# A change to a kernel

A Trainium2 kernel in raw Bass. Each change is traced through the code before it is run; then its result is given, and at the end why.

## The inputs

From the reference program:

~~~python
kernel_name = 'mk_gnn_resnorm_d2_gnn_r8_7e2000'
~~~

The reference program's inputs, by name, type and shape:

~~~text
x: float32 [12500, 256]
src: int32 [200000]
dst: int32 [200000]
edge_attr_4: float32 [200000, 4]
edge_attr_8: float32 [200000, 8]
L0_gnn_W: float32 [256, 256]
L0_gnn_att_src: float32 [4, 64]
L0_gnn_att_dst: float32 [4, 64]
L0_gnn_bias: float32 [256]
L0_gnn_skip_W: float32 [256, 256]
L1_gnn_w1_s: float32 [64, 64]
L1_gnn_w1_v: float32 [64, 64]
L1_gnn_wsc_s: float32 [64, 64]
L1_gnn_wsc_v: float32 [64, 64]
L1_gnn_w2_s: float32 [128, 64]
L1_gnn_w2_v: float32 [128, 64]
L1_gnn_fc_w1: float32 [8, 64]
L1_gnn_fc_w2: float32 [64, 64]
L1_gnn_fc_w3: float32 [64, 256]
L1_gnn_g_s: float32 [64]
L1_gnn_g_v: float32 [64]
~~~

## The kernel

This version passes the check below. Parts that the changes do not touch are left out, as marked.

~~~python
from contextlib import ExitStack
import numpy as np
import concourse.bass as bass
from concourse import mybir
F32 = mybir.dt.float32
BF16 = mybir.dt.bfloat16
I32 = mybir.dt.int32
ALU = mybir.AluOpType
ACT = mybir.ActivationFunctionType
AX = mybir.AxisListType
RMAX = bass.bass_isa.ReduceOp.max
ds = bass.ds
P = 128
NO_NODE = 1 << 20
GROUP = 4
PAIR = 2
CHUNK = 7
TURN = 4
# ... lines 19 to 23 left out
def wait(eng, s, value):
    if not (isinstance(value, int) and value <= 0):
        eng.wait_ge(s, value)
# ... lines 27 to 30 left out
def landed(g, slot, dmas=1):
    return dmas * (16 // TURN * g + 16 - 16 // TURN * slot)
def steps(eng, n, lead, tail, step):
    first, last = 2 * TURN, (n - lead) // TURN * TURN
    for g in range(-lead, first):
        step(g, g % TURN, lambda v: 0 <= v < n)
    with eng.Fori(first // TURN, last // TURN) as i:
        for slot in range(TURN):
            step(i * TURN + slot, slot, lambda v: True)
    for g in range(last, n + tail):
        step(g, g % TURN, lambda v: 0 <= v < n)
def kernel_body(nc, x, xT, edges_sd, window_ends, ea8, ea4, W, WT, att_src, att_dst, bias, skip_W,
                                w1_s, w1_v, wsc_s, wsc_v, w2_s, w2_v, fc_w1, fc_w2, fc_w3, g_s, g_v, out,
                                n_nodes, n_edges):
    NB, NP, EW, T = sizes(n_nodes, n_edges)
    D = x.shape[1]
    H, C = att_src.shape
    MUL = w1_s.shape[0]
    NBAS = fc_w1.shape[0]
    HW = D + H
    WR = D + 4
    OR = D + 1
    NG, NU, NC = T // GROUP, T // PAIR, T // P
    NQ = -(-NC // 4)
    SLOPE, EPS = 0.2, 1e-5
    S8, S64 = float(1 / np.sqrt(float(NBAS))), float(1 / np.sqrt(float(MUL)))
    INV_SQRT3 = 0.5773502691896258
    assert NP <= 1 << 16 and D == 256 and H * C == D and MUL == C == 64 and NBAS == 8 and NB <= P and D == 4 * MUL
    def dram(name, shape, dt):
        return nc.dram_tensor(name, shape, dt).ap()
# ... lines 61 to 67 stand in the diff
    with ExitStack() as ctx:
        def sb(name, shape, dt=F32):
            return ctx.enter_context(nc.sbuf_tensor(name, shape, dt))
        def sem(name):
            return ctx.enter_context(nc.semaphore(name))
        def sems(prefix, names):
            return [sem(f"{prefix}_{n}") for n in names.split()]
# ... lines 75 to 81 stand in the diff
        rank_i = sb("rank_i", [P, 1], I32)
# ... lines 83 to 89 stand in the diff
        rows = sb("rows", [33, T], I32)
        block_row, window_row = rows[0:1, :], rows[32:33, :]
        amax = sb("amax", [P, 2 * H])
        gmax = sb("gmax", [P, 2 * H])
        spread = sb("spread", [1, 2])
        wide = sb("wide", [1, 1], I32)
        BIG = NB * 3 * D // 2
        big = sb("big", [P, BIG])
        ACC = BIG - NB * HW
        TABLES = 2 * EW + 2 * T + 4 * NC * P
# ... lines 100 to 102 left out
        tables = big[:, ACC:]
# ... lines 104 to 106 left out
        def cut_of(name, where, limit, n, at=None):
            at = used.get(name, 0) if at is None else at
# ... lines 109 to 111 left out
        def cut(n, new_stage=False):
            return cut_of("arena", arena, ARENA, n, 0 if new_stage else None)
# ... lines 114 to 117 left out
        ends = tables[0:NB, 0:2 * EW].rearrange("p (s w) -> p s w", s=2)
        iota_t = tables[:, 2 * EW:2 * EW + T]
        stepm = tables[0:NB, 2 * EW + T:2 * EW + 2 * T]
# ... lines 121 to 127 stand in the diff
        cnt = cut_a(8)
        two = cut_a(33)
        b128 = cut_a(NC)
        tile_col = cut_a(NC)
        wcol = cut_a(NC).bitcast(I32)
# ... lines 133 to 148 left out
        sh = cut(TURN * GROUP * 4).rearrange("p (s k d) -> p s k d", s=TURN, k=GROUP)
# ... lines 150 to 177 left out
        b_x1T = cut_b(2 * 2 * P).rearrange("p (s k n) -> p s k n", s=2, k=2)
        b_r = cut_b(2 * D).rearrange("p (s d) -> p s d", s=2)
        stat = sb("stat", [P, TURN, 6])
# ... lines 181 to 198 stand in the diff
        d_o = cut(TURN * D).rearrange("p (s d) -> p s d", s=TURN)
        d_q = cut(TURN * D).rearrange("p (s d) -> p s d", s=TURN)
        d_z = cut(TURN * D).rearrange("p (s d) -> p s d", s=TURN)
        d_out = cut(TURN * D).rearrange("p (s d) -> p s d", s=TURN)
        d_n = sb("d_n", [P, TURN, 8])
        (s_iota, s_zeroed, s_const, s_watt_in, s_w, s_scaled, s_ends, s_tab, s_tabp, s_win, s_watt, s_hwatt) = sems(
            "s", "iota zeroed const watt_in w scaled ends tab tabp win watt hwatt")
        s_flag, s_mcol, s_mrow, s_mps, s_mc, s_mdone = sems("m", "flag col row ps c done")
        s_xin = sems("s_xin", "0 1")
        s_zero = sem("s_zero")
        s_hst = sems("s_hst", "0 1")
        s_hps, s_hev, s_sdin, s_sdf, s_sdst, s_sdp, s_sdT, s_amax, s_gmax, s_lg, s_self, s_acc0, s_dl = sems(
            "s", "hps hev sdin sdf sdst sdp sdT amax gmax lg self acc0 dl")
        (s_idx, s_oh, s_otp, s_ots, s_ad, s_z, s_p, s_msg, s_agg, s_acc, s_f1, s_t1, s_h1, s_f2, s_t2, s_h2, s_f3,
         s_wev) = sems("a", "idx oh otp ots ad z p msg agg acc f1 t1 h1 f2 t2 h2 f3 wev")
        slots = "0 1 2 3"
        s_hg, s_otst, s_ea, s_sh, s_wst = (sems(f"a_{n}", slots) for n in ("hg", "otst", "ea", "sh", "wst"))
        (s_rden, s_bt, s_bsum, s_bskip, s_bv, s_bm, s_be, s_belu, s_bs, s_bmv, s_brstd, s_bx1, s_bxp, s_bxT, s_by,
# ... lines 217 to 236 stand in the diff
        def one(v, i):
            return v[ds(i, 1)].rearrange("o p d -> (o p) d")
        def when_wide(eng):
# ... lines 240 to 246 left out
        def _(sp):
            loads = [0]
            def load(to, what, done=s_w):
                sp.dma_start(to, what).then_inc(done, 16)
                loads[0] += 1
# ... lines 252 to 256 left out
            for h in range(H):
                at = h % 2 * C
                load(att[at:at + C, h // 2, h:h + 1], att_src[h].rearrange("(c o) -> c o", o=1), s_watt_in)
                load(att[at:at + C, h // 2, H + h:H + h + 1], att_dst[h].rearrange("(c o) -> c o", o=1), s_watt_in)
            def load_x(c, s, before):
                wait(sp, s_hps, before)
                sp.dma_start(x_in[:, s, :, :], xv[:, :, ds(c * (CHUNK * P), CHUNK * P)]).then_inc(s_xin[s], 16)
# ... lines 264 to 266 left out
            load(brow[:, :], bias.rearrange("(o n) -> o n", o=1))
            for m, s_part, v_part in ((0, w1_s, w1_v), (1, wsc_s, wsc_v)):
                load(wm[0:MUL, 0, m, 0:MUL], s_part)
                load(wm[MUL:P, 0, m, MUL:P], v_part)
                load(wm[0:MUL, 1, m, 0:MUL], v_part)
# ... lines 272 to 277 stand in the diff
                for to, of in ((0, 0), (1, 2), (2, 1), (3, 3)):
                    load(fc3[i * MUL:(i + 1) * MUL, to * MUL:(to + 1) * MUL], fc_w3[:, of * MUL:(of + 1) * MUL])
            load(gfull[:, 0:MUL], g_s.rearrange("(o n) -> o n", o=1).to_broadcast([P, MUL]))
            for d in range(1, 4):
                load(gfull[:, MUL * d:MUL * (d + 1)], g_v.rearrange("(o n) -> o n", o=1).to_broadcast([P, MUL]))
            assert loads[0] == N_W_ATT + N_W
# ... lines 284 to 291 stand in the diff
            def step_a(g, s, there):
                e = (s + 3) % TURN
                if there(g + 3):
                    wait(sp, s_f1, g)
                    sp.dma_start(eat[0:2 * NBAS, e, :], one(ea8, g + 3)).then_inc(s_ea[e], 16)
                if there(g):
# ... lines 298 to 301 left out
                    sp.dma_start(sh[:, s, :, :], ea4[:, ds(g * GROUP, GROUP), :]).then_inc(s_sh[s], 16)
# ... lines 303 to 319 left out
            def step_b(b, s, there):
                n = (s + 3) % TURN
                if there(b + 3):
# ... lines 323 to 328 left out
                    sp.dma_start(b_xT[:, n, :, :], xv[:, :, ds((b + 3) * P, P)]).then_inc(s_bin[n], 16)
# ... lines 330 to 336 left out
            sp.wait_ge(s_blo, NB)
            wv = w_tab.rearrange("(w p) d -> w p d", p=P)
            def step_c(u, s, there):
# ... lines 340 to 356 stand in the diff
            pb = [q[0:NP, :].rearrange("(b p) d -> b p d", p=P) for q in part]
            def step_d(b, s, there):
                if there(b + 4):
# ... lines 360 to 370 left out
        def _(pool):
# ... lines 372 to 385 left out
            if NB * HW > TABLES:
                g.memset(tables[:, TABLES:], 0.0).then_inc(s_acc0, 1)
# ... lines 388 to 394 left out
            with pool.Fori(1, NCH // 2) as i:
                for s in range(2):
                    store_h(i * 2 + s, s)
# ... lines 398 to 406 stand in the diff
                with pool.Fori(0, T) as t:
                    wait_apart(pool, s_mcol, t + 1)
                    pool.indirect_dma_start(m_row, None, h_tab, bass.IndirectOffsetOnAxis(ap=m_idx[:, 0:1], axis=0)
# ... lines 410 to 420 left out
            def step_b(b, s, there):
                n = (s + 2) % TURN
                if there(b + 2):
                    hs = b_h[:, n, :]
                    hs4 = hs.rearrange("p (h c) -> p h c", h=H)
                    wait_apart(pool, s_bin[n], landed(b + 2, n, 3))
                    g.tensor_tensor(hs4, hs4, pself[:, ds(b + 2, 1), :].rearrange("p o (h c) -> p (o h) c", c=1
                                                                                  ).to_broadcast([P, H, C]),
                                    ALU.mult).then_inc(s_bt, 1)
# ... lines 430 to 438 left out
            def step_c(u, s, there):
# ... lines 440 to 465 left out
        def _(act):
# ... lines 467 to 496 left out
            def step_a(g, s, there):
# ... lines 498 to 525 left out
                if there(g + 1):
# ... lines 527 to 529 left out
                    a.copy(ots[:, n, :, :], otp).then_inc(s_ots, 1)
            steps(act, NG, 3, 3, step_a)
            def step_b(b, s, there):
# ... lines 533 to 540 left out
                if there(b - 2):
# ... lines 542 to 544 left out
                    a.copy(b_x1[:, o, D:].rearrange("p (j u) -> p j u", j=2), maps[:, :, 1, :]).then_inc(s_bout, 1)
                if there(b - 1):
                    wait(act, s_bxp, b)
                    wait(act, s_by, b - 2)
                    a.copy(b_x1T[:, m % 2, :, :], PS[:, 2, 0:256].rearrange("p (k n) -> p k n", k=2)).then_inc(s_bxT, 1)
                if there(b - 2):
                    wait(act, s_br, b - 1)
                    a.copy(y3[:, ds(b - 2, 1), 1, :].rearrange("p o d -> p (o d)"), b_r[:, s % 2, :]).then_inc(s_bmid, 1)
# ... lines 553 to 555 left out
                act.wait_ge(s_bst[s], 16 * len(range(s, NB, TURN)))
            def step_c(u, s, there):
                o = (s - 3) % TURN
# ... lines 559 to 585 stand in the diff
                if there(b + 1):
                    wait(act, s_do, b + 2)
                    wait(act, s_dms, b - 2)
                    a.activation(d_q[:, n, 0:MUL], d_o[:, n, 0:MUL], ACT.Square, scale=float(1 / np.sqrt(MUL)),
# ... lines 590 to 594 left out
        def _(pe):
            mm = nc.tensor.matmul
            pe.wait_ge(s_const, 1)
            pe.wait_ge(s_tab, TAB_WINDOWS)
            mm(PS[0:NB, 7, 64:65], upper[0:NB, 0:NB], cnt[0:NB, 3:4], start=True, stop=True).then_inc(s_tabp, 1)
# ... lines 600 to 603 left out
            for c in range(-(-T // 512)):
                e = min(T, (c + 1) * 512)
                last = mm(PS[0:33, c, 0:e - c * 512], two[0:NB, :], stepm[:, c * 512:e], start=True, stop=True)
            last.then_inc(s_tabp, 1)
            pe.wait_ge(s_watt_in, 16 * N_W_ATT)
            for k in range(2):
                for m in range(2):
                    last = mm(PS[:, 6, k * 2 * H:(k + 1) * 2 * H], WTs[:, m, k * P:(k + 1) * P], att[:, m, :],
                              start=(m == 0), stop=(m == 1))
            last.then_inc(s_watt, 1)
            pe.wait_ge(s_hwatt, 1)
            pe.wait_ge(s_win, 1)
            def node_maps(c, s, arrived):
                pe.wait_ge(s_xin[s], arrived)
                for k in range(CHUNK):
                    wait(pe, s_hev, 2 * (CHUNK * (c - 1) + k + 1))
                    for j in range(2):
                        last = mm(PS[:, k, 0:D + 2 * H], x_in[:, s, j, k * P:(k + 1) * P], Wx[:, j, :],
# ... lines 622 to 630 left out
            for q in range(NQ):
# ... lines 632 to 634 left out
                for w, z in enumerate((sd_f[:, :, 0, :], sd_f[:, :, 1, :])):
                    for c in range(4 * q, min(4 * q + 4, NC)):
                        last = nc.tensor.transpose(PS[:, 2 * w + q % 2, c % 4 * P:(c % 4 + 1) * P], z[:, c, :],
# ... lines 638 to 641 left out
            with when_wide(pe):
                with pe.Fori(0, T) as t:
# ... lines 644 to 646 left out
                    for h in range(H):
                        last = nc.tensor.transpose(PS[:, 0, h * P:(h + 1) * P],
# ... lines 649 to 652 left out
            def step_a(g, s, there):
                n, m, p, o = (s + 1) % TURN, (s - 1) % TURN, (s - 2) % TURN, (s - 3) % TURN
                def third_layer():
                    wait(pe, s_h2, g - 2)
                    wait(pe, s_wev, 6 * (g - 3))
                    for k in range(2):
                        for i in range(2):
                            last = mm(PS[:, 4 + i, k * D:(k + 1) * D],
# ... lines 661 to 687 left out
                if there(g):
                    wait(pe, s_ots, g + 1)
                    wait(pe, s_z, 5 * (g - 1) + 1)
                    for k in range(GROUP):
                        last = mm(PS[:, 1, k * 6 * H:(k + 1) * 6 * H], ots[:, s, k, :],
                                  ac3[:, ds(b[k], 1), :, :].rearrange("p o i j -> p (o i j)"), start=True, stop=True)
                    last.then_inc(s_ad, 1)
                if there(g + 1):
                    wait(pe, s_oh, g + 2)
                    wait(pe, s_ots, g + 1)
                    for k in range(GROUP):
                        last = nc.tensor.transpose(otp[:, k, :], oh[:, n, k, :].bitcast(BF16)[:, 1::2], ident_b[:, :])
                    last.then_inc(s_otp, 1)
# ... lines 701 to 703 left out
            def step_b(b, s, there):
                m, n = (s - 1) % TURN, (s + 2) % TURN
                if there(b - 2):
# ... lines 707 to 709 left out
                    for j in range(2):
                        last = mm(PS[:, 3 + n % 2, j * D:(j + 1) * D], b_x1T[:, n % 2, j, :],
                                  wm[:, j, :, :].rearrange("p m u -> p (m u)"), start=True, stop=True)
                    last.then_inc(s_by, 1)
                if there(b + 2):
                    wait(pe, s_bin[n], landed(b + 2, n, 3))
# ... lines 716 to 718 left out
                    mm(PS[:, n % 2, 0:D], ones[0:1, :], brow[:, :], start=False, stop=True).then_inc(s_bskip, 1)
                if there(b - 1):
                    wait(pe, s_bx1, 2 * b)
                    wait(pe, s_bxT, b - 1)
                    for j in range(2):
                        last = nc.tensor.transpose(PS[:, 2, j * P:(j + 1) * P], b_x1[:, m, j * P:(j + 1) * P], ident[:, :])
                    last.then_inc(s_bxp, 1)
# ... lines 726 to 766 stand in the diff
                            last = mm(PS[:, Y_BANK[n % 2], k * D:(k + 1) * D], c_ot[:, n // 2, n % 2 * PAIR + k, :],
# ... lines 768 to 783 stand in the diff
                if there(b + 3):
                    wait(pe, s_din[n], landed(b + 3, n, GROUP))
                    wait(pe, s_do, b)
                    for k in range(GROUP):
                        last = mm(PS[:, n, 0:OR], ident[:, :], d_p[:, n, k, :], start=(k == 0), stop=(k == GROUP - 1))
                    last.then_inc(s_dsum, 1)
            steps(pe, NB, 3, 0, step_d)
        @block.vector
        def _(dve):
            v = nc.vector
            v.memset(att[:, :, :], 0.0)
            v.memset(wm[:, :, :, :], 0.0)
# ... lines 796 to 802 stand in the diff
            v.tensor_scalar(ident_b[:, :], iota_n[:, :], part_no[:, 0:1], None, ALU.is_equal)
            v.tensor_copy(rank_b[:, :], rank)
            v.tensor_scalar(rank_top[:, :], rank, 2.5, None, ALU.mult)
# ... lines 806 to 831 left out
            v.tensor_scalar(wcol[:, :], tile_col[:, :], float(EW - 1), None, ALU.min).then_inc(s_win, 1)
            dve.wait_ge(s_win, 1)
            v.memset(tables[:, 0:2 * EW + 2 * T], 0.0).then_inc(s_acc0, 1)
            dve.wait_ge(s_w, 16 * N_W)
            v.tensor_scalar(wm[:, :, :, :], wm[:, :, :, :], S64, None, ALU.mult)
            v.tensor_scalar(fc3[:, :], fc3[:, :], S64 / 2, None, ALU.mult)
            v.tensor_scalar(fc2[:, :], fc2[:, :], S64 / 2, None, ALU.mult)
            v.tensor_scalar(fc1[:, :], fc1[:, :], S8, None, ALU.mult)
            v.tensor_scalar(w2m[MUL:P, 0, :], w2m[MUL:P, 0, :], INV_SQRT3, None, ALU.mult).then_inc(s_scaled, 1)
            dve.wait_ge(s_sdin, 16 * NC)
            v.tensor_copy(sd_f[:, :, 0, :], sd_in[:, :, 0, :])
# ... lines 843 to 854 stand in the diff
                lg[0] += 1
                ins.then_inc(s_lg, 1)
                dve.wait_ge(s_lg, lg[0])
            def leaky(to, z):
                return v.scalar_tensor_tensor(to, z, SLOPE, z, ALU.mult, ALU.max)
# ... lines 860 to 868 left out
            v.tensor_scalar(wide[:, :], spread[:, 0:1], RANGE, None, ALU.is_gt).then_inc(s_flag, 1)
# ... lines 870 to 874 left out
            with when_wide(dve):
                dve.wait_ge(s_dl, NQ)
                v.tensor_copy(top, a_src).then_inc(s_mdone, 1)
                with dve.Fori(0, T) as t:
                    b = dve.value_load(block_row[:, ds(t, 1)], min_val=0, max_val=NB - 1)
                    dve.wait_ge(s_mps, t + 1)
                    v.tensor_scalar(m_out, PS[:, 1, 0:P], part_no[:, 0:1], -HUGE, ALU.not_equal, ALU.mult).then_inc(s_mc, 1)
# ... lines 882 to 891 left out
                dve.wait_ge(s_mdone, T + 1)
# ... lines 893 to 901 left out
            link_lg(v.tensor_tensor(lt[:, :, 0:H], lt[:, :, 0:H], top, ALU.subtract))
            assert lg[0] == LG_SELF
            dve.wait_ge(s_dl, NQ)
            v.tensor_scalar(valid[:, :], dloc[:, :], 0.0, None, ALU.is_ge).then_inc(s_dl, 1)
            dve.wait_ge(s_dl, NQ + 1)
# ... lines 907 to 913 stand in the diff
                    return v.scalar_tensor_tensor(to, t, 1.0, z, ALU.add, ALU.mult)
                def message(k):
                    x = hg[:, o, k, 0:D].rearrange("p (h c) -> p h c", h=H)
                    v.tensor_tensor(x, x, hg[:, o, k, D:HW].rearrange("p (h o) -> p h o", o=1).to_broadcast([P, H, C]),
                                    ALU.mult).then_inc(s_msg, 1)
                def add_up(k):
# ... lines 920 to 923 left out
                    v.tensor_tensor(x, x, PS[:, 2 + k % 2, 0:HW], ALU.add).then_inc(s_acc, 1)
# ... lines 925 to 930 left out
                if there(g - 1):
                    wait(dve, s_ad, g)
                    v.tensor_reduce(ad[:, m % 2, :, :],
                                    PS[:, 1, 0:GROUP * 6 * H].rearrange("p (k i j) -> p k j i", k=GROUP, i=3),
                                    AX.X, ALU.add).then_inc(s_z, 1)
# ... lines 936 to 939 left out
                if there(g - 1):
                    wait(dve, s_hg[m], landed(g - 1, m, GROUP))
                    wait(dve, s_z, 5 * g - 4)
                    v.tensor_tensor(za[:, m % 2, :, :], hg[:, m, :, D:HW], ad[:, m % 2, :, 0:H], ALU.add).then_inc(s_z, 1)
# ... lines 944 to 987 left out
            def step_b(b, s, there):
# ... lines 989 to 999 left out
                if there(b + 1):
                    wait(dve, s_bsum, b + 2)
                    wait(dve, s_bskip, b + 2)
                    v.tensor_tensor(b_v[:, n, :], b_h[:, n, :], PS[:, n % 2, 0:D], ALU.add).then_inc(s_bv, 1)
# ... lines 1004 to 1007 left out
                if there(b - 1):
                    wait(dve, s_brstd, b)
                    wait(dve, s_bst[m], landed(b - 5, m) if there(b - 5) else 0)
                    normalized(b_x1[:, m, 0:MUL], b_v[:, m, 0:MUL], m).then_inc(s_bx1, 1)
# ... lines 1012 to 1014 left out
                if there(b - 1):
                    normalized(b_x1[:, m, MUL:D].rearrange("p (d u) -> p d u", d=3),
                               b_v[:, m, MUL:D].rearrange("p (u d) -> p d u", d=3), m).then_inc(s_bx1, 1)
# ... lines 1018 to 1020 left out
                if there(b - 3):
                    wait(dve, s_bmid, b - 2)
                    v.tensor_tensor(y3[:, ds(b - 3, 1), 2, :].rearrange("p o d -> p (o d)"), b_r[:, (s + 1) % 2, :],
                                    y3[:, ds(b - 3, 1), 1, :].rearrange("p o d -> p (o d)"), ALU.subtract).then_inc(s_blo, 1)
                if there(b - 2):
                    maps = PS[:, 3 + s % 2, :].rearrange("p (j m u) -> p j m u", j=2, m=2)
                    wait(dve, s_bout, b - 1)
                    v.tensor_tensor(b_r[:, s % 2, :].rearrange("p (j u) -> p j u", j=2), maps[:, :, 0, :],
                                    y3[:, ds(b - 2, 1), 0, :].rearrange("p o (j u) -> p (o j) u", j=2), ALU.subtract
# ... lines 1030 to 1080 stand in the diff
                    wait(dve, s_drs, b)
                    v.scalar_tensor_tensor(d_z[:, m, 0:MUL], d_o[:, m, 0:MUL], d_n[:, m, 4:5], gfull[:, 0:MUL],
                                           ALU.mult, ALU.mult).then_inc(s_dn, 1)
                    v.scalar_tensor_tensor(d_z[:, m, MUL:D], d_o[:, m, MUL:D], d_n[:, m, 5:6], gfull[:, MUL:D],
                                           ALU.mult, ALU.mult).then_inc(s_dn, 1)
                if there(b + 1):
                    wait(dve, s_ddn, b + 2)
                    wait(dve, s_dx[n], landed(b + 1, n))
                    v.scalar_tensor_tensor(d_o[:, n, :], PS[:, n, 0:D], d_n[:, n, 1:2], d_x[:, n, D:], ALU.mult,
                                           ALU.add).then_inc(s_do, 1)
                if there(b):
                    wait(dve, s_dsq, b + 1)
                    v.tensor_scalar(d_n[:, s, 2:4], d_n[:, s, 6:8], EPS, None, ALU.add).then_inc(s_dms, 1)
                if there(b - 1):
                    wait(dve, s_dn, 2 * b)
                    v.tensor_tensor(d_z[:, m, :], d_z[:, m, :], d_x[:, m, 0:D], ALU.add).then_inc(s_dz, 1)
# ... lines 1097 to 1100 left out
                if there(b - 2):
                    wait(dve, s_drstd, b - 1)
                    wait(dve, s_dst[n2], landed(b - 6, n2) if there(b - 6) else 0)
                    normalized(d_out[:, n2, 0:MUL], d_z[:, n2, 0:MUL], n2).then_inc(s_dout, 1)
# ... lines 1105 to 1107 left out
                if there(b - 2):
                    normalized(d_out[:, n2, MUL:D].rearrange("p (u d) -> p d u", d=3),
                               d_z[:, n2, MUL:D].rearrange("p (d u) -> p d u", d=3), n2).then_inc(s_dout, 1)
# ... lines 1111 to 1154 left out
~~~

## The check

Each version is built for the chip and then run in the instruction-level simulator with its race detector on. The run must end, and the outputs must be finite and agree with the reference within bounds. A version can fail by a data race, a semaphore race, a deadlock, NaN or inf, wrong values, a read of memory that it has not written, or a refusal by the build. The simulator fills memory that was never written with NaN and refuses most reads of bytes that still belong to an earlier tile.

## Change 1, to the kernel above

~~~diff
--- before.py
+++ after.py
@@ -61,7 +61,7 @@
     h_tab = dram("h_tab", [NP, HW], F32)
     w_tab = dram("w_tab", [T * P, WR], F32)
     ot_tab = dram("ot_tab", [NG, P, GROUP * P], BF16)
-    src_tab = dram("src_tab", [T, 2, P], BF16)
+    src_tab = dram("src_tab", [T, P], F32)
     x1_tab = dram("x1_tab", [NP, 2 * D], F32)
     ZERO = -(-(NP + P) // (NG * 32))
     part = [dram(f"part{k}", [NG * 32 * ZERO, OR], F32) for k in range(GROUP)]
@@ -75,7 +75,6 @@
         PS = ctx.enter_context(nc.psum_tensor("PS", [P, 8, 512], F32))
         ident = sb("ident", [P, P])
         ident_b = sb("ident_b", [P, P], BF16)
-        ones_b = sb("ones_b", [2, P], BF16)
         part_no = sb("part_no", [P, 1])
         trash = sb("trash", [P, 1])
         half = sb("half", [P, 2])
@@ -83,7 +82,7 @@
         rank = rank_i[:, :].bitcast(F32)
         rank_b = sb("rank_b", [P, 1], BF16)
         rank_top = sb("rank_top", [P, 1])
-        w2m = sb("w2m", [P, 2, MUL])
+        w2m = sb("w2m", [P, 3, MUL])
         gfull = sb("gfull", [P, D])
         srcF = sb("srcF", [P, T])
         valid = sb("valid", [P, T], BF16)
@@ -121,7 +120,6 @@
         at = 2 * EW + 2 * T
         sd_in = tables[:, at:at + 2 * NC * P].bitcast(I32).rearrange("p (c w e) -> p c w e", c=NC, w=2)
         sd_f = tables[:, at + 2 * NC * P:at + 4 * NC * P].rearrange("p (c w e) -> p c w e", c=NC, w=2)
-        sd_parts = tables[:, at:at + NC * P].bitcast(BF16).rearrange("p (c w e) -> p c w e", c=NC, w=2)
         x_in = cut_a(4 * CHUNK * P, True).rearrange("p (s k n) -> p s k n", s=2, k=2)
         h_out = cut_a(2 * CHUNK * HW).rearrange("p (s k d) -> p s k d", s=2, k=CHUNK)
         bounds = cut_a(2)
@@ -181,18 +179,24 @@
         mv = sb("mv", [P, TURN, 4])
         wt = cut(TURN * PAIR * WR, True).rearrange("p (s k d) -> p s k d", s=TURN, k=PAIR)
         c_ot = cut(2 * GROUP * P // 2).bitcast(BF16).rearrange("p (s k e) -> p s k e", s=2, k=GROUP)
-        c_parts = cut(2 * GROUP * P // 2).bitcast(BF16).rearrange("p (s e) -> p s e", s=2)[0:2, :, :]
-        mid = cut(2 * PAIR * 2 * D).rearrange("p (s k c u) -> p s k c u", s=2, k=PAIR, c=8)
-        midT = cut(PAIR * 4 * P).rearrange("p (k c e) -> p k c e", k=PAIR, c=4)
-        oT_sb = cut(4 * P).rearrange("p (j e) -> p j e", j=4)
+        mid = cut(2 * PAIR * 6 * MUL).rearrange("p (s k c u) -> p s k c u", s=2, k=PAIR, c=6)
+        midT = cut(PAIR * 3 * P).rearrange("p (k c e) -> p k c e", k=PAIR, c=3)
+        oT_sb = cut(5 * P).rearrange("p (j e) -> p j e", j=5)
+        o_sb = cut(PAIR * D).rearrange("p (k d) -> p k d", k=PAIR)
         same = cut(TURN * PAIR * P).rearrange("p (s k e) -> p s k e", s=TURN, k=PAIR)
         o_cmb = cut(TURN * PAIR * OR).rearrange("p (s k d) -> p s k d", s=TURN, k=PAIR)
         evs = cut(PAIR * 3 * MUL).rearrange("p (k d u) -> p k d u", k=PAIR, d=3)
+        turned = cut(PAIR * 3 * MUL).rearrange("p (k d u) -> p k d u", k=PAIR, d=3)
         evt = cut(PAIR * MUL).rearrange("p (k u) -> p k u", k=PAIR)
         c_d = sb("c_d", [P, TURN, PAIR])
         c_idx = sb("c_idx", [P, TURN, PAIR], I32)
-        Y_BANK, T_BANK, SR_BANK, OT_BANK, O_BANK, CNT_BANK = (0, 1), (2, 3), 4, 5, 6, 7
-        counts = PS[:, CNT_BANK, 0:PAIR * 2].rearrange("p (k c) -> p k c", k=PAIR)
+        c_sh = sb("c_sh", [P, TURN, PAIR, 3])
+        Y_BANK, T_BANK, O_BANK, OT_BANK, SUM_BANK = (0, 1), (2, 3), 4, (5, 6), 7
+        oT = PS[:, 5:7, :].rearrange("p b n -> p (b n)")[:, 0:5 * P].rearrange("p (j e) -> p j e", j=5)
+        OT_S, OT_A, OT_D = 4, 0, (1, 3, 2)
+        o_s = PS[:, T_BANK[1], 3 * P:4 * P]
+        o_v = PS[:, O_BANK, :].rearrange("p (j k u) -> p k j u", j=4, k=PAIR)
+        counts = PS[:, OT_BANK[1], 2 * P:2 * P + PAIR * 2].rearrange("p (k c) -> p k c", k=PAIR)
         c_num = sb("c_num", [P, TURN, PAIR, 2])
         d_p = cut(TURN * GROUP * OR, True).rearrange("p (s k d) -> p s k d", s=TURN, k=GROUP)
         d_x = cut(TURN * 2 * D).rearrange("p (s d) -> p s d", s=TURN)
@@ -217,20 +221,21 @@
          s_bout, s_br, s_bmid, s_blo) = sems(
             "b", "rden t sum skip v m e elu s mv rstd x1 xp xT y out r mid lo")
         s_bin, s_bst = sems("b_in", slots), sems("b_st", slots)
-        (s_cy, s_csr, s_csame, s_cix, s_cpr, s_cmid, s_ccnt, s_cnum, s_cmt, s_cmT, s_coT, s_coTsb, s_co, s_ccmb) = sems(
-            "c", "y sr same ix pr mid cnt num mt mT oT oTsb o cmb")
-        s_cw, s_cin, s_add = (sems(f"c_{n}", slots) for n in ("w", "in", "add"))
+        (s_cy, s_csh, s_csame, s_cix, s_cpr, s_cmid, s_ccnt, s_cnum, s_cmt, s_cmT, s_coT, s_coTsb, s_co, s_cos, s_cov, s_cturn, s_csum, s_ccmb) = sems(
+            "c", "y sh same ix pr mid cnt num mt mT oT oTsb o os ov turn sum cmb")
+        s_cw, s_add = sems("c_w", slots), sems("c_add", slots)
+        s_cin, s_cpa = sems("c_in", "0 1"), sems("c_pa", "0 1")
         (s_dsum, s_ddeg, s_ddn, s_do, s_dsq, s_dms, s_drs, s_dn, s_dz, s_dmv, s_drstd, s_dout) = sems(
             "d", "sum deg dn o sq ms rs n z mv rstd out")
         s_din, s_dx, s_dst = sems("d_in", slots), sems("d_x", slots), sems("d_st", slots)
         block = ctx.enter_context(nc.Block())
         TAB_WINDOWS, TAB_STEPS = 5, 8
-        SD_PARTS = 3
+        SD_PARTS = 1
         LG_PARTS, LG_SELF = 10, 13
         HUGE, RANGE = 1e30, 60.0
         IN_RANGE = "both rows are clamped to their range where they are built"
         N_W_ATT = 2 + 2 * H
-        N_W = 2 + 8 + 2 + 2 * 6 + 4
+        N_W = 2 + 8 + 3 + 2 * 6 + 4
         NCH = NB // CHUNK
         xv = xT.rearrange("(k p) n -> p k n", p=P)
         x1b = x1_tab.rearrange("(b p) d -> b p d", p=P)
@@ -272,6 +277,7 @@
                 load(wm[MUL:P, 1, m, MUL:P], v_part)
             load(w2m[:, 0, :], w2_s)
             load(w2m[:, 1, :], w2_v)
+            load(w2m[0:MUL, 2, :], w2_v[MUL:2 * MUL, :])
             for i in range(2):
                 load(fc1[i * NBAS:(i + 1) * NBAS, i * MUL:(i + 1) * MUL], fc_w1)
                 load(fc2[i * MUL:(i + 1) * MUL, i * MUL:(i + 1) * MUL], fc_w2)
@@ -284,8 +290,8 @@
             with sp.Fori(1, NCH // 2) as i:
                 for s in range(2):
                     load_x(i * 2 + s, s, (i * 2 + s - 1) * CHUNK)
-            sp.wait_ge(s_sdf, 3)
-            sp.dma_start(src_tab.rearrange("(c p) w e -> p c w e", p=P), sd_parts).then_inc(s_sdst, 16)
+            sp.wait_ge(s_sdf, SD_PARTS)
+            sp.dma_start(src_tab.rearrange("(c p) e -> p c e", p=P), sd_f[:, :, 0, :]).then_inc(s_sdst, 16)
             sp.wait_ge(s_hst[0], 16 * (NCH // 2))
             sp.wait_ge(s_hst[1], 16 * (NCH // 2))
             sp.wait_ge(s_sdp, NQ)
@@ -340,17 +346,21 @@
                 if s % 2 == 0 and there(u + 4):
                     wait(sp, s_cy, u + 2)
                     sp.dma_start(c_ot[:, s // 2, :, :].rearrange("p k e -> p (k e)"), one(ot_tab, u // 2 + 2)
-                                 ).then_inc(s_cin[s], 16)
-                    wait(sp, s_csr, u + 2)
-                    sp.dma_start(c_parts[:, s // 2, :].rearrange("w (k e) -> w k e", k=GROUP),
-                                 src_tab[ds((u + 4) * PAIR, GROUP), :, :].rearrange("k w e -> w k e")
-                                 ).then_inc(s_cin[s], 16)
+                                 ).then_inc(s_cin[s // 2], 16)
                 n = (s + 3) % TURN
                 if there(u + 3):
                     w = numbers(sp, window_row, (u + 3) * PAIR, PAIR, EW)
                     wait(sp, s_cmid, u)
+                    wait(sp, s_csh, u)
                     for k in range(PAIR):
                         sp.dma_start(wt[:, n, k, :], one(wv, w[k])).then_inc(s_cw[n], 16)
+                if s % 2 == 0 and there(u):
+                    wait(sp, s_csum, u - 2)
+                    wait(sp, s_ccnt, u - 2)
+                    sp.dma_start(same[:, s:s + 2, :, :].rearrange("p s k e -> p (s k e)"),
+                                 src_tab[ds(u * PAIR, GROUP), :].rearrange("(o k) e -> o (k e)", o=1
+                                                                          ).to_broadcast([P, GROUP * P])
+                                 ).then_inc(s_cpa[s // 2], 16)
             steps(sp, NU, 4, 0, step_c)
             for k in range(GROUP):
                 sp.wait_ge(s_add[k], 16 * NG)
@@ -398,9 +408,8 @@
             pool.wait_ge(s_amax, 1)
             g.partition_all_reduce(gmax[:, :], amax[:, :], P, RMAX).then_inc(s_gmax, 1)
             pool.wait_ge(s_sdp, NQ)
+            pool.wait_ge(s_sdst, 16)
             g.memset(tables[:, TABLES - 2 * NC * P:TABLES], 0.0).then_inc(s_acc0, 1)
-            pool.wait_ge(s_sdst, 16)
-            g.memset(tables[:, 2 * EW + 2 * T:2 * EW + 2 * T + NC * P], 0.0).then_inc(s_acc0, 1)
             for s in range(2):
                 pool.wait_ge(s_hst[s], 16 * (NCH // 2))
             with when_wide(pool):
@@ -559,27 +568,33 @@
                 def transposed(k):
                     wait(act, s_coT, u - 1)
                     wait(act, s_cmt, PAIR * (u - 1) + k + 1)
-                    a.copy(midT[:, k, :, :], PS[:, T_BANK[k], :].rearrange("p (c e) -> p c e", c=4)).then_inc(s_cmT, 1)
+                    a.copy(midT[:, k, :, :], PS[:, T_BANK[k], 0:3 * P].rearrange("p (c e) -> p c e", c=3)
+                           ).then_inc(s_cmT, 1)
                 if there(u - 2):
-                    wait(act, s_ccnt, u - 1)
-                    wait(act, s_cix, 2 * (u - 5))
-                    a.copy(c_num[:, (s + 2) % TURN, :, :], counts).then_inc(s_cnum, 1)
+                    wait(act, s_coT, u - 1)
+                    wait(act, s_co, u - 2)
+                    a.copy(oT_sb[:, :, :], oT).then_inc(s_coTsb, 1)
+                if there(u - 1):
+                    transposed(0)
+                    transposed(1)
                 if there(u - 3):
                     q = o % 2 * PAIR
-                    wait(act, s_co, u - 2)
+                    wait(act, s_ccnt, u - 2)
+                    wait(act, s_cix, 2 * (u - 6))
+                    a.copy(c_num[:, o, :, :], counts).then_inc(s_cnum, 1)
                     wait_apart(act, s_cnum, u - 2)
                     for k in range(PAIR):
                         wait(act, s_add[q + k], 8 * (u - 3) - 8 * (o % 2) - 16 if there(u - 7) else 0)
-                    a.copy(o_cmb[:, o, :, 0:D].rearrange("p k (j u) -> p k j u", j=4),
-                           PS[:, O_BANK, :].rearrange("p (j k u) -> p k j u", j=4, k=PAIR))
+                    a.copy(o_cmb[:, o, :, 0:D], PS[:, SUM_BANK, :].rearrange("p (k d) -> p k d", k=PAIR))
                     a.copy(o_cmb[:, o, :, D], c_num[:, o, :, 0]).then_inc(s_ccmb, 1)
                 if there(u - 2):
-                    wait(act, s_coT, u - 1)
-                    wait(act, s_co, u - 2)
-                    a.copy(oT_sb[:, :, :], PS[:, OT_BANK, :].rearrange("p (j e) -> p j e", j=4)).then_inc(s_coTsb, 1)
-                if there(u - 1):
-                    transposed(0)
-                    transposed(1)
+                    wait(act, s_co, u - 1)
+                    wait(act, s_csum, u - 2)
+                    a.copy(o_sb[:, :, 0:MUL], o_s.rearrange("p (k u) -> p k u", k=PAIR)).then_inc(s_cos, 1)
+                if there(u):
+                    wait(act, s_cw[s], landed(u, s, PAIR))
+                    wait(act, s_cov, u - 3)
+                    a.copy(c_sh[:, s, :, :], wt[:, s, :, D + 1:D + 4]).then_inc(s_csh, 1)
             steps(act, NU, 0, 3, step_c)
             def step_d(b, s, there):
                 n = (s + 1) % TURN
@@ -726,41 +741,55 @@
             steps(pe, NB, 2, 2, step_b)
             pe.wait_ge(s_blo, NB)
             def step_c(u, s, there):
-                n, m = (s + 1) % TURN, (s - 1) % TURN
-                def combine(k):
+                n, m, o = (s + 1) % TURN, (s - 1) % TURN, (s - 3) % TURN
+                def transpose_mid(k):
                     wait(pe, s_cmid, u)
                     wait(pe, s_cmT, PAIR * (u - 2) + k + 1)
-                    for j in range(4):
-                        last = mm(PS[:, T_BANK[k], j * P:(j + 1) * P],
-                                  mid[:, m % 2, k, 2 * j:2 * j + 2, :].rearrange("p c u -> p (c u)"),
-                                  same[:, m, k, :], start=True, stop=True)
+                    if k == 1:
+                        wait(pe, s_cos, u - 2)
+                    for j in range(3):
+                        last = nc.tensor.transpose(PS[:, T_BANK[k], j * P:(j + 1) * P],
+                                                   mid[:, m % 2, k, 2 * j:2 * j + 2, :].rearrange("p c u -> p (c u)"),
+                                                   ident[:, :])
                     last.then_inc(s_cmt, 1)
+                def sum_equal():
+                    wait(pe, s_cos, u - 2)
+                    wait(pe, s_cov, u - 2)
+                    wait(pe, s_csame, u - 2)
+                    wait(pe, s_ccmb, u - 3)
+                    for k in range(PAIR):
+                        last = mm(PS[:, SUM_BANK, k * D:(k + 1) * D], same[:, o, k, :], o_sb[:, k, :], start=True,
+                                  stop=True)
+                    last.then_inc(s_csum, 1)
                 def count():
-                    wait(pe, s_cnum, u - 1)
+                    wait(pe, s_cnum, u - 3)
                     for k in range(PAIR):
-                        eq = same[:, m, k, :].bitcast(BF16)[:, 1::2]
-                        mm(counts[:, k, 0:1], eq, valid[:, ds((u - 1) * PAIR + k, 1)], start=True, stop=True)
+                        eq = same[:, o, k, :].bitcast(BF16)[:, 1::2]
+                        mm(counts[:, k, 0:1], eq, valid[:, ds((u - 3) * PAIR + k, 1)], start=True, stop=True)
                         last = mm(counts[:, k, 1:2], eq, rank_b[:, :], start=True, stop=True)
                     last.then_inc(s_ccnt, 1)
                 if there(u - 2):
-                    wait(pe, s_cmT, PAIR * (u - 1))
                     wait(pe, s_coTsb, u - 2)
-                    for first, n_comps in ((0, 1), (1, 3)):
+                    wait(pe, s_cnum, u - 3)
+                    for row, which, chunk, n_chunks, to in ((0, 0, 0, 1, OT_S), (0, 1, 1, 1, OT_A), (MUL, 1, 1, 2, 1),
+                                                            (0, 2, 2, 1, 3)):
+                        rows_used = slice(row, P if which == 0 else row + MUL)
                         for k in range(PAIR):
-                            last = mm(PS[k * MUL:(k + 1) * MUL, OT_BANK, first * P:(first + n_comps) * P],
-                                      w2m[:, min(first, 1), :],
-                                      midT[:, k, first:first + n_comps, :].rearrange("p c e -> p (c e)"),
-                                      start=True, stop=True, tile_position=(0, k * MUL))
+                            if which == 0:
+                                wait(pe, s_cmT, PAIR * (u - 1))
+                            last = mm(oT[k * MUL:(k + 1) * MUL, to:to + n_chunks, :].rearrange("p j e -> p (j e)"),
+                                      w2m[rows_used, which, :],
+                                      midT[rows_used, k, chunk:chunk + n_chunks, :].rearrange("p c e -> p (c e)"),
+                                      start=True, stop=True, tile_position=(row, k * MUL))
                     last.then_inc(s_coT, 1)
                 if there(u + 1):
                     b = numbers(pe, block_row, (u + 1) * PAIR, PAIR, NB)
                 if there(u - 1):
-                    combine(0)
-                    combine(1)
-                    count()
+                    transpose_mid(0)
+                    transpose_mid(1)
                 if there(u + 1):
                     if n % 2 == 0:
-                        wait(pe, s_cin[n], landed(u + 1, n, 2))
+                        wait(pe, s_cin[n // 2], landed(u + 1, n))
                     wait(pe, s_cmid, u)
                     for k in range(PAIR):
                         for i in (2, 1, 0):
@@ -768,16 +797,19 @@
                                       y3[:, ds(b[k], 1), i, :].rearrange("p o d -> p (o d)"),
                                       start=(i == 2), stop=(i == 0))
                     last.then_inc(s_cy, 1)
+                if there(u - 3):
+                    sum_equal()
+                    wait(pe, s_coTsb, u - 1 if there(u - 2) else u - 2)
+                    count()
                 if there(u - 2):
                     wait(pe, s_coTsb, u - 1)
-                    wait(pe, s_ccmb, u - 2)
-                    for j in range(4):
-                        last = nc.tensor.transpose(PS[:, O_BANK, j * P:(j + 1) * P], oT_sb[:, j, :], ident[:, :])
+                    wait(pe, s_cmT, PAIR * u if there(u - 1) else PAIR * (u - 1))
+                    nc.tensor.transpose(o_s, oT_sb[:, OT_S, :], ident[:, :])
+                    wait(pe, s_cov, u - 2)
+                    for j, of in enumerate((OT_A,) + OT_D):
+                        last = nc.tensor.transpose(PS[:, O_BANK, j * P:(j + 1) * P], oT_sb[:, of, :], ident[:, :])
                     last.then_inc(s_co, 1)
-                if n % 2 == 0 and there(u + 1):
-                    wait(pe, s_csame, u + 1)
-                    mm(PS[:, SR_BANK, :], ones_b[:, :], c_parts[:, n // 2, :], start=True, stop=True).then_inc(s_csr, 2)
-            steps(pe, NU, 1, 2, step_c)
+            steps(pe, NU, 1, 3, step_c)
             pe.wait_ge(s_ccmb, NU)
             def step_d(b, s, there):
                 n = (s + 3) % TURN
@@ -796,7 +828,6 @@
             for tile in (zeros, fc2, two):
                 v.memset(tile[:, :], 0.0)
             v.memset(ones[:, :], 1.0)
-            v.memset(ones_b[:, :], 1.0)
             v.memset(fc1[:, :], 0.0).then_inc(s_zeroed, 1)
             dve.wait_ge(s_iota, 1)
             v.tensor_scalar(ident[:, :], iota_n[:, :], part_no[:, 0:1], None, ALU.is_equal)
@@ -843,12 +874,8 @@
             v.tensor_tensor(sd_f[:, :, 1, :], sd_in[:, :, 1, :],
                             b128[:, :].rearrange("p (c o) -> p c o", o=1).to_broadcast([P, NC, P]),
                             ALU.subtract).then_inc(s_sdf, 1)
-            dve.wait_ge(s_sdf, 1)
-            v.tensor_copy(sd_parts[:, :, 0, :], sd_f[:, :, 0, :]).then_inc(s_sdf, 1)
-            dve.wait_ge(s_sdf, 2)
-            v.tensor_tensor(sd_parts[:, :, 1, :], sd_f[:, :, 0, :], sd_parts[:, :, 0, :], ALU.subtract).then_inc(s_sdf, 1)
             dve.wait_ge(s_sdf, SD_PARTS)
-            v.memset(tables[:, 2 * EW + 2 * T + NC * P:TABLES - 2 * NC * P], 0.0).then_inc(s_acc0, 1)
+            v.memset(tables[:, 2 * EW + 2 * T:TABLES - 2 * NC * P], 0.0).then_inc(s_acc0, 1)
             dve.wait_ge(s_hev, 2 * NB)
             lg = [0]
             def link_lg(ins):
@@ -907,7 +934,7 @@
             v.scalar_tensor_tensor(valid[:, :], dloc[:, :], float(P), valid[:, :], ALU.is_lt, ALU.mult).then_inc(s_dl, 1)
             for s in range(2):
                 dve.wait_ge(s_hst[s], 16 * (NCH // 2))
-            dve.wait_ge(s_acc0, 5 if NB * HW > TABLES else 4)
+            dve.wait_ge(s_acc0, 4 if NB * HW > TABLES else 3)
             def step_a(g, s, there):
                 n, m, o = (s + 2) % TURN, (s - 1) % TURN, (s - 2) % TURN
                 def half_silu(to, t, z):
@@ -1030,51 +1057,60 @@
                                     ).then_inc(s_br, 1)
             steps(dve, NB, 1, 3, step_b)
             def step_c(u, s, there):
-                m = (s - 2) % TURN
-                if s % 2 == 0 and there(u):
-                    wait(dve, s_csr, u + 2)
-                    wait(dve, s_cmt, PAIR * (u - 2))
-                    wait(dve, s_ccnt, u - 2)
-                    v.tensor_tensor(same[:, s:s + 2, :, :].rearrange("p s k e -> p (s k) e"),
-                                    PS[:, SR_BANK, :].rearrange("p (k e) -> p k e", k=GROUP),
-                                    srcF[:, ds(u * PAIR, GROUP)].rearrange("p (k o) -> p k o", o=1
-                                                                           ).to_broadcast([P, GROUP, P]),
-                                    ALU.is_equal).then_inc(s_csame, 2)
+                m = s
                 if there(u):
                     y = PS[:, Y_BANK[s % 2], :].rearrange("p (k d u) -> p k d u", k=PAIR, d=4)
                     w = wt[:, s, :, 0:D].rearrange("p k (a b u) -> p k a b u", a=2, b=2)
                     sh1 = wt[:, s, :, D + 1:D + 4].rearrange("p k (d o) -> p k d o", o=1).to_broadcast([P, PAIR, 3, MUL])
-                    q = mid[:, s % 2, :, 1, :]
                     wait(dve, s_cy, u + 1)
                     wait(dve, s_cw[s], landed(u, s, PAIR))
                     wait(dve, s_cmt, PAIR * (u - 1))
                     def spread(z):
                         return z.rearrange("p k (o u) -> p k o u", o=1).to_broadcast([P, PAIR, 3, MUL])
                     v.tensor_tensor(evs[:, :, :, :], y[:, :, 1:4, :], sh1, ALU.mult).then_inc(s_cpr, 1)
-                    v.tensor_tensor(mid[:, s % 2, :, 0:2, :], w[:, :, :, 0, :],
+                    v.tensor_tensor(mid[:, s % 2, :, 0:3:2, :], w[:, :, :, 0, :],
                                     y[:, :, 0:1, :].to_broadcast([P, PAIR, 2, MUL]), ALU.mult).then_inc(s_cpr, 1)
-                if there(u - 2):
-                    wait(dve, s_cnum, u - 1)
+                    v.tensor_tensor(mid[:, s % 2, :, 3:6, :], y[:, :, 1:4, :], spread(w[:, :, 0, 1, :]), ALU.mult)
+                if there(u - 4):
+                    wait(dve, s_cnum, u - 3)
                     v.tensor_scalar(c_d[:, m, :], c_num[:, m, :, 1], rank_top[:, 0:1], trash[:, 0:1], ALU.is_ge, ALU.mult
                                     ).then_inc(s_cix, 1)
                 if there(u):
                     wait(dve, s_cpr, 4 * u + 1)
                     v.tensor_tensor(evt[:, :, :], evs[:, :, 0, :], evs[:, :, 1, :], ALU.add).then_inc(s_cpr, 1)
-                    wait(dve, s_cpr, 4 * u + 2)
-                    v.tensor_tensor(mid[:, s % 2, :, 2:8:2, :], spread(q), sh1, ALU.mult)
-                    v.tensor_tensor(mid[:, s % 2, :, 3:8:2, :], y[:, :, 1:4, :], spread(w[:, :, 0, 1, :]), ALU.mult)
+                if there(u - 3):
+                    wait(dve, s_co, u - 2)
+                    wait(dve, s_csh, u - 2)
+                    wait(dve, s_csum, u - 3)
+                    v.tensor_tensor(turned[:, :, :, :], o_v[:, :, 0:1, :].to_broadcast([P, PAIR, 3, MUL]),
+                                    c_sh[:, (s - 3) % TURN, :, :].rearrange("p k (d o) -> p k d o", o=1
+                                                                            ).to_broadcast([P, PAIR, 3, MUL]),
+                                    ALU.mult).then_inc(s_cturn, 1)
+                if there(u):
                     wait(dve, s_cpr, 4 * u + 3)
                     v.tensor_tensor(evt[:, :, :], evt[:, :, :], evs[:, :, 2, :], ALU.add).then_inc(s_cpr, 1)
-                if there(u - 2):
-                    wait(dve, s_cix, 2 * u - 3)
+                if there(u - 3):
+                    wait(dve, s_cturn, u - 2)
+                    v.tensor_tensor(o_sb[:, :, MUL:D].rearrange("p k (d u) -> p k d u", d=3), turned[:, :, :, :],
+                                    o_v[:, :, 1:4, :], ALU.add).then_inc(s_cov, 1)
+                if there(u - 4):
+                    wait(dve, s_cix, 2 * u - 7)
                     for k in range(PAIR):
-                        wait(dve, s_add[m % 2 * PAIR + k], 8 * (u - 6) + 16 - 8 * (m % 2) if there(u - 6) else 0)
-                    v.tensor_tensor(c_idx[:, m, :], c_d[:, m, :], srcF[:, ds((u - 2) * PAIR, PAIR)], ALU.max
+                        wait(dve, s_add[m % 2 * PAIR + k], 8 * (u - 8) + 16 - 8 * (m % 2) if there(u - 8) else 0)
+                    v.tensor_tensor(c_idx[:, m, :], c_d[:, m, :], srcF[:, ds((u - 4) * PAIR, PAIR)], ALU.max
                                     ).then_inc(s_cix, 1)
                 if there(u):
                     wait(dve, s_cpr, 4 * u + 4)
-                    v.tensor_tensor(q, evt[:, :, :], w[:, :, 1, 1, :], ALU.mult).then_inc(s_cmid, 1)
-            steps(dve, NU, 0, 2, step_c)
+                    v.tensor_tensor(mid[:, s % 2, :, 1, :], evt[:, :, :], w[:, :, 1, 1, :], ALU.mult
+                                    ).then_inc(s_cmid, 1)
+                p = (s - 2) % TURN
+                if p % 2 == 0 and there(u - 2):
+                    wait(dve, s_cpa[p // 2], landed(u - 2, p))
+                    eq = same[:, p:p + 2, :, :].rearrange("p s k e -> p (s k) e")
+                    v.tensor_tensor(eq, eq, srcF[:, ds((u - 2) * PAIR, GROUP)].rearrange("p (k o) -> p k o", o=1
+                                                                                         ).to_broadcast([P, GROUP, P]),
+                                    ALU.is_equal).then_inc(s_csame, 2)
+            steps(dve, NU, 0, 4, step_c)
             def step_d(b, s, there):
                 n2, n, m = (s + 2) % TURN, (s + 1) % TURN, (s - 1) % TURN
                 if there(b - 1):
~~~

### Trace

1. Inventory, in diff order.
- `src_tab` becomes `[T, P]` F32.
- `ones_b` goes. `w2m` gains a third plane. `sd_parts` goes.
- The stage-c arena is recut: `c_parts` goes, `mid` has 6 components, `midT` 3 chunks, `oT_sb` 5 slots, and `o_sb` and `turned` are new. `c_sh` is a separate tensor.
- PSUM map: Y in 0/1, T in 2/3, `o_s` in bank 3 columns 384–511, O in 4, oT in 5–6, `counts` in bank 6 columns 256–259, sums in 7.
- Semaphores: `s_csr` out; csh, cos, cov, cturn, csum, cpa in; `s_cin` has two entries.
- `SD_PARTS` is 1 and `N_W` rises by one.
- SP loads `same` by a broadcast DMA. Pool and DVE memsets are regrouped, and the acc0 target falls by one.
- Step c is rewritten on ACT, PE and DVE.

2. Setup.
- acc0 increments: the optional pool memset, DVE `tables[:, 0:2*EW+2*T]`, DVE on the whole `sd_in`, and pool on `sd_f`. That makes 4 or 3, as waited.
- Pool now waits `s_sdp` and `s_sdst` before clearing `sd_f`, so both the PE transposes and the store have read it. `sd_in` is read only by the DVE conversions ahead of its memset.
- The store of `sd_f[:, :, 0, :]` waits `s_sdf` 1, which the second in-order DVE instruction posts.
- Is `src_tab` read before its store lands? Pool waits `s_sdst`, then posts acc0; DVE waits acc0 before stage a, and SP waits `s_blo` NB before step c. That closes it.

3. Resources. Semaphore names add up to about 155, against the 256 on the core, of which some are reserved. Arena change in words: −512 −512 −256 +128 +512 +384 = −256. The separate tensors change by +256 −256 +96 bytes, so space is no concern. The one new `load` matches `N_W` +1. Rows 64–127 of `w2m` plane 2 are never written; are they read? `rows_used` for `which == 2` is 0:64, so no.

4. Algebra. `mid` components: 0 = w00·y0, 2 = w10·y0 (from `0:3:2`), 3–5 = y_d·w01, 1 = evt·w11.
- Chunk 0 through `w2m[:,0]` goes to slot 4.
- Chunk 1 rows 0–63 (component 2) through the first half of w2_v go to slot 0.
- Rows 64–127 of chunks 1 and 2 (components 3 and 5) go to slots 1 and 2.
- Chunk 2 rows 0–63 (component 4) through plane 2, the second half of w2_v, go to slot 3.

`OT_D = (1, 3, 2)` therefore restores d = 0, 1, 2. Then `turned` = A·sh_d and the add gives the old vector result, because sh is per edge and the map is linear. `sum_equal` applies the symmetric `same` afterwards, which commutes with w2. The INV_SQRT3 scale still sits on `w2m[MUL:P, 0]`. The `o_v` view `(j k u)` matches the transposes of partition order (k u).

5. `same`. SP at even u waits csum u−2 and ccnt u−2, so units up to u−3 are finished, and the slots held u−4 and u−3. `s_cpa[s//2]` gets 16 every four units. `landed(0,0)` = 16, `landed(2,2)` = 16, `landed(4,0)` = 32, all in agreement. DVE compares in place at step u for units u−2 and u−1, posting 2. For unit 0 PE at step 3 waits csame 1 and 2 have been posted; at step 4, for unit 1, it waits 2. The last load starts at row (NU−2)·2, and four rows end at T. `s_cin[n//2]` with `landed(u+1, n)` follows the same arithmetic.

6. PSUM bank 3. `transpose_mid(1)` at step u waits cos u−2, and the last `o_s` written, at step u−1, is unit u−3: copied. The `o_s` transpose waits cmT 2u, so ACT has read unit u−1's T. In the tail, u = NU+1 waits 2·NU, the full count. ACT's `o_s` copy waits `s_co` u−1.

7. Banks 5 and 6. The w2 matmuls at step u wait coTsb u−2 (unit u−3 copied) and cnum u−3 (unit u−4 copied; its count ran at step u−1). `count` waits coTsb u−1, so ACT's two-bank read is finished before bank 6 is written; at u = NU+2 it waits NU. Bank 4: PE waits cov u−2, and DVE's last read posts cov. Bank 7: ccmb u−3 covers unit u−4. No group accumulates here apart from Y, whose k halves run one after the other.

8. Row tiles. Matmuls at `tile_position=(0, …)` and `(64, …)` both write bank 5, back to back, with no wait between them. The Trainium skill's PSUM page warns that different row tiles may not write one bank at once, and that software must separate them. On silicon this is a real exposure in quadrants 0–1 and 2–3. The columns are disjoint and both writers are on the PE queue, which the page says starts and completes matmuls in program order. Whether the race detector models two row tiles of one engine is not shown; this is the open suspicion.

9. SBUF reuse.
- `o_sb` scalar half: ACT waits csum u−2 before writing unit u−2. Vector half: `turned` waited csum u−3 earlier on the same queue, which covers unit u−4's reader.
- `c_sh` slot: cov u−3 frees unit u−4.
- `wt`: SP waits both cmid u and csh u for the slot of unit u−1.
- `midT`: ACT waits coT u−1. `mid`: DVE waits cmt 2(u−1).
- `c_num` slot (s−3): unit u−7 is freed by cix 2(u−6).
- `c_idx` for unit u−4 waits the add of unit u−8: 8(u−8)+16−8·parity, which is 16 for unit 0 and 32 for unit 2.

ACT reads SUM_BANK after ccnt; that is later than csum on PE, and matmuls complete in order.

10. Is there a cycle? At step u, PE needs ACT u−1, then DVE u up to cov, then ACT u's first copies. DVE u needs PE u−1, ACT u−1 and `wt` issued at SP u−3. ACT u's count copy needs PE u's count, which needs only ACT u's earlier `oT` copy. PE's `o_s` needs `transposed`, placed before that count wait in ACT. SP u's csum u−2 needs PE u, while `wt` through u+3 is already issued. Every dependency goes backward. DVE's tail of 4 reaches unit NU−1 of `c_idx`; PE's and ACT's tails of 3 reach the last sum.

11. Stage edges. Step d on PE waits ccmb NU, after all cos and cov. Banks 3 and 4 of stage b are read before blo, because `s_br` follows `s_bout`. `same` is now first written by SP after blo; the stage-b layout lines (150–177) are left out, so overlap with a store still in flight cannot be decided.

12. Operands. Each new DVE op has one PSUM input. Outputs are F32. Matmul row 64 matches operands starting at partition 64. The ACT read over two banks is allowed, as the skill's errata page says for trn2.

13. Weighing. No printed line leaves an access unordered, a count short or a value changed. The riskiest new access is bank 6, shared by oT slot 4 and `counts`; it is closed by `wait(pe, s_cnum, u - 3)` and the coTsb wait before `count()`. The row-tile writes into bank 5 remain the main doubt, with the arena placement behind it. The forecast is a pass.

Verdict before the run: it passes the check (chance of passing: 73 in 100).

### Result

The version failed with a data race.

~~~text
PsumBankConflict: PSUM bank conflict (core 0): PE WRITE(PS) and the earlier PE WRITE(PS) both use PSUM bank 5, partitions 0-31, and nothing orders them: the earlier instruction is PE instruction #8445 and engine PE is only synchronized with PE instructions through #8436. PSUM collision: two Tensor Engine matmuls from different row tiles (stationary operands at SBUF partitions 0 and 64, tiling mode 64x64) write the same PSUM bank quadrant (partitions 0-63 and 0-63) without ordering. The PE array runs different row tiles of one tiling mode concurrently; on trn2 this is NRT error 1004 (PSUM_COLLISION) at 4 or more fp32 columns per matmul and silently wrong sums at 1-2 columns.
Prior Instruction I-5844 :  PE Matmult out=[dt.float32@PS_set+2560:[[4096, 64], [1, 128]]] in=[dt.float32@arena_set+4256:[[10400, 64], [1, 128]], dt.float32@w2m_set+64:[[192, 64], [1, 64]]] start_tensor_calc=True stop_tensor_calc=True tile_size=(64, 64) tile_position=(0, 0) 
Current Instruction I-5846 :  PE Matmult out=[dt.float32@PS_set+2688:[[4096, 64], [1, 256]]] in=[dt.float32@arena_set+669856:[[10400, 64], [1, 256]], dt.float32@w2m_set+12352:[[192, 64], [1, 64]]] start_tensor_calc=True stop_tensor_calc=True tile_size=(64, 64) tile_position=(64, 0) 
  F
~~~

## Trying a fix

Step 8 suspected exactly this: I-5844 (row tile 0, slot 0) and I-5846 (row tile 64, slots 1–2) write bank 5, partitions 0–63, unordered. Queue order is insufficient. Slot 3 repeats it. Row-64 slots need bank 6; shifting `oT` supplies that without extra waits.

~~~diff
--- before.py
+++ after.py
@@ -193,6 +193,6 @@
         c_sh = sb("c_sh", [P, TURN, PAIR, 3])
         Y_BANK, T_BANK, O_BANK, OT_BANK, SUM_BANK = (0, 1), (2, 3), 4, (5, 6), 7
-        oT = PS[:, 5:7, :].rearrange("p b n -> p (b n)")[:, 0:5 * P].rearrange("p (j e) -> p j e", j=5)
-        OT_S, OT_A, OT_D = 4, 0, (1, 3, 2)
+        oT = PS[:, 5:7, :].rearrange("p b n -> p (b n)")[:, P:6 * P].rearrange("p (j e) -> p j e", j=5)
+        OT_S, OT_A, OT_D = 1, 0, (3, 2, 4)
         o_s = PS[:, T_BANK[1], 3 * P:4 * P]
         o_v = PS[:, O_BANK, :].rearrange("p (j k u) -> p k j u", j=4, k=PAIR)
@@ -772,6 +772,6 @@
                     wait(pe, s_coTsb, u - 2)
                     wait(pe, s_cnum, u - 3)
-                    for row, which, chunk, n_chunks, to in ((0, 0, 0, 1, OT_S), (0, 1, 1, 1, OT_A), (MUL, 1, 1, 2, 1),
-                                                            (0, 2, 2, 1, 3)):
+                    for row, which, chunk, n_chunks, to in ((0, 0, 0, 1, OT_S), (0, 1, 1, 1, OT_A), (MUL, 1, 1, 2, 3),
+                                                            (0, 2, 2, 1, 2)):
                         rows_used = slice(row, P if which == 0 else row + MUL)
                         for k in range(PAIR):
~~~

Slots 0–2 now fill bank 5 columns 128–511, all from row 0; slots 3–4 fill bank 6 columns 0–255, all from row 64. `counts` stays at 256–259 behind the same waits. `OT_D` (3, 2, 4) keeps component order. Remaining risks are the 128-row scalar matmul beside 64-row ones in bank 5, and a later fault hidden by this early stop, such as arena reuse. A pass is likelier than not. Chance of passing: 77 in 100.

The patched version passed the check.

The run confirms that separating the row tiles by bank clears the reported race and that the remapped slots give correct values; the patched version was not run on a chip. It cures the fault: it adds no wait and gives up no part of the change. The two hunks depend on each other and were tested only together. The pass also means that the check finds no fault behind the first one.

## Why change 1 failed

The deciding rule is stated in the message and in the warning that step 8 cites: two row tiles of one tiling mode may not write one PSUM bank quadrant without ordering.

Before the change the loop `for first, n_comps in ((0, 1), (1, 3))` used all 128 rows of `w2m` at row position 0, so there was only one row tile. A chip would meet the fault too: these outputs are wider than the 4 columns from which the error is raised.

The trace in hindsight. Step 8 found the pair and the missing wait, then set against them that "The columns are disjoint and both writers are on the PE queue". Neither point helps. The hazard goes by bank and quadrant, not by shared bytes, and program order on the queue does not keep different row tiles from running at the same time.

The page that step 8 cites already gives a chip error for such a pair. The entries with `row` 0 and `MUL`, whose `to` slots below 4 all lay in bank 5, were enough to decide.

Step 13 then wrote "No printed line leaves an access unordered" while keeping the row-tile writes as "the main doubt", and ranked bank 6 as the riskiest access. Step 7 treated banks 5 and 6 for reads and for reuse between units, not for writes within one unit. Step 12 is wrong in one detail that does no harm: the rewritten compare into `same` has no PSUM input, so the new DVE instructions have at most one. The arithmetic of steps 3, 5 and 9 holds.

To carry over. When a change splits matmuls over row tiles, compute the PSUM bank and quadrants of each output; two row tiles of one tiling mode that share them need a wait or an explicit drain between them, or separate banks or quadrants, and queue order or disjoint columns do not suffice.
